# A change to a kernel

A Trainium2 kernel in raw Bass. Each change is traced through the code before it is run; then its result is given, and at the end why.

## The inputs

From the reference program:

~~~python
kernel_name = 'mk_xattn_ffn_d1_seqx_r4_383a61'
~~~

The reference program's inputs, by name, type and shape:

~~~text
x: float32 [1, 2048, 256]
ctx_768: float32 [1, 1601, 192]
mask_BxS2_bk0: bool [1, 1601]
L0_xattn_ln_x_g: float32 [192]
L0_xattn_ln_x_b: float32 [192]
L0_xattn_ln_l_g: float32 [256]
L0_xattn_ln_l_b: float32 [256]
L0_xattn_qn_g: float32 [64]
L0_xattn_kn_g: float32 [64]
L0_xattn_Wq: float32 [256, 256]
L0_xattn_Wkv: float32 [512, 192]
L0_xattn_Wlkv: float32 [512, 256]
L0_xattn_Wo: float32 [256, 256]
L0_xattn_bo: float32 [256]
L0_ffn_router_w: float32 [8, 256]
L0_ffn_w13: float32 [8, 256, 1024]
L0_ffn_w2: float32 [8, 512, 256]
~~~

## The kernel

This version passes the check below. Parts that the changes do not touch are left out, as marked.

~~~python
import concourse.bass as bass
from concourse import mybir
from contextlib import ExitStack
F32 = mybir.dt.float32
F32R = mybir.dt.float32r
I32 = mybir.dt.int32
U8 = mybir.dt.uint8
ALU = mybir.AluOpType
ACT = mybir.ActivationFunctionType
AX = mybir.AxisListType.X
P = 128
TOK, DIM = 2048, 256
CTX, CIN = 1601, 192
H, D = 4, 64
E, I = 8, 512
NT = TOK // P
NC = -(-CTX // P)
NK = NC + NT
KEYS = NK * P
A = D + 2
QB = 4
QW = QB * P
NB = NT // QB
UNITS = H * NB
NP = (NK + 1) // 2
NPT = 4
NG = -(-KEYS // 512)
PIECE = KEYS // NG
assert PIECE * NG == KEYS
NM = QB * NG
ROWS = 2 * TOK
BLK = P
# ... lines 33 to 42 stand in the diff
RMS_EPS = 1e-8
class Step:
    def __init__(self, i, off):
        self.i, self.off = i, off
    @property
    def v(self):
        return self.off if self.i is None else 2 * self.i + self.off
    @property
    def half(self):
# ... lines 52 to 66 left out
class Unit:
    def __init__(self, b, h):
# ... lines 69 to 71 left out
        self.last = self.u == UNITS - 1
        self.fin = b > 0
        self.tile = QB * (b - 1) + h
        self.pairs = self.u // 2
        self.next_h = (h + 1) % H
        self.next_b = b + (h + 1) // H
def run_units(body):
    for b in range(NB):
        for h in range(H):
            body(Unit(b, h))
def after(eng, s, n):
    if n:
        eng.wait_ge(s, n)
# ... lines 85 to 91 stand in the diff
    def bank(name, n=1, at=stack):
        return at.enter_context(nc.psum_tensor(name, [P, n, 512], F32))
    with stack:
        names = {}
        def sem(name):
            if name not in names:
# ... lines 98 to 111 stand in the diff
        knat = sb("knat", [P, 2, H, A], at=pro)
        xn = sb("xn", [P, 2, DIM], at=pro)
        pro.close()
        acc_d = sb("acc_d", [P, 2, QW], at=pro)
        acc_p = sb("acc_p", [P, 2, QW], at=pro)
        oT_a = sb("oT_a", [P, QW], at=pro)
        on = sb("on", [P, QB, 2 * D], at=pro)
        x2 = sb("x2", [P, DIM], at=pro)
        x3 = sb("x3", [P, DIM], at=pro)
        pro.close()
        xg = sb("xg", [P, 2, DIM])
        xTe = sb("xTe", [P, 2, 2, 2, P], F32R)
        hs = sb("hs", [P, I])
        hTe = sb("hTe", [P, 2, I // P, P], F32R)
        ysb = sb("ysb", [P, 2, DIM])
        big = ExitStack()
        S1 = sb("S1", [P, H, KEYS], F32R, at=big)
        S2 = sb("S2", [P, H, KEYS], F32R, at=big)
        QT = sb("QT", [P, 2, TOK], at=big)
# ... lines 131 to 134 left out
        top = ExitStack()
        V = sb("V", [P, NK, DIM], at=top)
        t0 = ExitStack()
        wl = sb("wl", [P, 2, 3 * DIM], at=t0)
        wc = sb("wc", [P, 2, 2 * DIM], at=t0)
        xT = sb("xT", [P, 2, 2, P], at=t0)
        qn = sb("qn", [P, 2, DIM], at=t0)
        m_u8 = sb("m_u8", [P, NC], U8, at=t0)
        gcol = sb("gcol", [P, 2], at=t0)
        gT = sb("gT", [P, 1], at=t0)
        mvs = sb("mvs", [P, NK, 2], at=t0)
        st6 = sb("st6", [P, NK, 6], at=t0)
        rsd = sb("rsd", [P, NK], at=t0)
        sda = sb("sda", [P, NK], at=t0)
        va = sb("va", [P, NK], at=t0)
        ss = sb("ss", [P, 2 * H], at=t0)
# ... lines 151 to 173 stand in the diff
        x2t = sb("x2t", [P, QB, DIM], at=t2)
        x3t = sb("x3t", [P, QB, DIM], at=t2)
        x3Tt = sb("x3Tt", [P, QB, 2, P], at=t2)
        st2t = sb("st2t", [P, QB, 6], at=t2)
        mv2t = sb("mv2t", [P, QB, 2], at=t2)
        sd2t = sb("sd2t", [P, QB], at=t2)
        rs2t = sb("rs2t", [P, QB], at=t2)
        zrow = sb("zrow", [P, DIM], at=t2)
# ... lines 182 to 213 left out
        t2.close()
        big.close()
        W = sb("W", [P, E, 2, EW], F32R)
        ph = ExitStack()
# ... lines 218 to 222 left out
        ph.close()
# ... lines 224 to 227 left out
        ph.close()
        bFY = [bank(f"bFY{i}", at=ph) for i in range(QB)]
# ... lines 230 to 232 left out
        ph.close()
# ... lines 234 to 238 left out
        ph.close()
# ... lines 240 to 242 left out
        def heads(ap, lo=0, n=D):
            return ap.rearrange("p (h d) -> p h d", h=ap.shape[1] // n)
        @block.sync
        def _(sp):
            for n, (lo, hi) in enumerate(CTX_LOADS):
                sp.dma_start(ctxt[:, lo:hi, :], ctx_in[lo * P:hi * P, :].rearrange("(t p) d -> p t d", p=P))\
                    .then_inc(sem(f"ctx_in{n}"), 16)
            sp.wait_ge(sem("ctx_pad"), 1)
            sp.dma_start(ctxt[0:CTX - (NC - 1) * P, NC - 1, :], ctx_in[(NC - 1) * P:CTX, :])\
                .then_inc(sem("ctx_in_l"), 16)
            sp.dma_start(V[:, NC:NK, :], x.rearrange("(t p) d -> p t d", p=P)).then_inc(sem("x_in"), 16)
            sp.dma_start(wl[:], w_lat.rearrange("(k p) n -> p k n", p=P)).then_inc(sem("wl_in"), 16)
# ... lines 255 to 299 stand in the diff
            for i in range(QB):
                sp.wait_ge(sem("x2"), NF + i + 1)
                sp.dma_start(ot[NF + i, :, :], x2t[:, i, :]).then_inc(sem("ox_t"), 16)
                sp.wait_ge(sem("x3"), NF + i + 1)
                sp.dma_start(xlt[NF + i, :, :], x3t[:, i, :]).then_inc(sem("ol_t"), 16)
            sp.wait_ge(sem("zrow"), 1)
            sp.dma_start(out[TOK:TOK + BLK, :], zrow[:]).then_inc(sem("pad_out"), 16)
            sp.wait_ge(sem("ox"), 16 * NF)
            sp.wait_ge(sem("ol"), 16 * NF)
            sp.wait_ge(sem("ox_t"), 16 * QB)
            sp.wait_ge(sem("ol_t"), 16 * QB)
            sp.wait_ge(sem("pad_out"), 16)
# ... lines 312 to 327 stand in the diff
                pool.sem_inc(sem("pool_held"), 1)
            pool.memset(ident[:], 0.0).then_inc(sem("id0"), 1)
            pool.memset(ctxt[:, NC - 1, :], 0.0).then_inc(sem("ctx_pad"), 1)
            pool.memset(mcol[:], 0.0).then_inc(sem("mc0"), 1)
            pool.wait_ge(sem("id0"), 1)
            pool.affine_select(out=ident[:], in_=ident[:], compare_op=ALU.not_equal, fill=1.0, base=0,
                               pattern=[[-1, P]], channel_multiplier=1).then_inc(sem("ident"), 1)
            pool.memset(knat[:, :, :, D:D + 1], -1.0).then_inc(sem("kn0"), 1)
# ... lines 336 to 338 left out
            pool.wait_ge(sem("kn0"), 1)
            pool.memset(S2[D:P, :, :].bitcast(F32), 0.0).then_inc(sem("s20"), 1)
            pool.wait_ge(sem("s20"), 1)
            def k_mask(t):
                if not (t.i is None and t.off < 2):
                    pool.wait_ge(sem("kT_mm"), t.v - 1)
                pool.wait_ge(sem("mcol"), 1)
                held()
# ... lines 347 to 360 stand in the diff
                if n == 0:
                    after(pool, sem("zm"), w.u)
                else:
                    pool.wait_ge(sem("z_p"), NZ * w.u + n)
                pool.wait_ge(sem("exp"), NP * w.u + max(p, q) + 1)
                one = acc_p[:] if p < 0 else PT[:, p % NPT, :, :]
                pool.tensor_tensor(acc_p[:], one, PT[:, q % NPT, :, :], ALU.add).then_inc(sem("z_p"), 1)
            def z_merge(w):
                pool.wait_ge(sem("z_p"), NZ * w.u + NZ)
                pool.wait_ge(sem("z_d"), len(DVE_SUMS) * w.u + len(DVE_SUMS))
# ... lines 371 to 379 stand in the diff
                z_merge(w)
            pool.wait_ge(sem("c_bo"), 16)
            run_units(unit)
            pool.wait_ge(sem("pv"), NP * UNITS)
            NF = NT - QB
            for i in range(QB):
                pool.wait_ge(sem(f"xin_t{i}"), 16)
                pool.tensor_tensor(x2t[:, i, :], x2t[:, i, :], bob[:], ALU.add).then_inc(sem("xb"), 1)
            pool.iota(iot_i[:], pattern=[[1, P]], base=0, channel_multiplier=0).then_inc(sem("iota"), 1)
            pool.iota(tid_i[:], pattern=[[P, NT]], base=1, channel_multiplier=1).then_inc(sem("iota"), 1)
            pool.iota(pc_i[:], pattern=[[0, 1]], base=TOK + 1, channel_multiplier=1).then_inc(sem("iota"), 1)
            pool.memset(ones[:], 1.0).then_inc(sem("ones"), 1)
            pool.memset(U[:], 1.0).then_inc(sem("u0"), 1)
            pool.wait_ge(sem("u0"), 1)
# ... lines 394 to 404 stand in the diff
                if not (s.i is None and s.off < 2):
                    pool.wait_ge(sem("xTe_mm"), s.v - 1)
                    pool.wait_ge(sem(f"g_in{s.par}"), 16 * s.half)
                held()
                pool.tensor_copy(ring_g[:, s.par:s.par + 1], gidx[:, bass.ds(s.v, 1)]).then_inc(sem("rg"), 1)
                pool.wait_ge(sem("rg"), s.v + 1)
                held()
                pool.indirect_dma_start(xg[:, s.par, :], None, xln_d,
                                        bass.IndirectOffsetOnAxis(ap=ring_g[:, s.par:s.par + 1], axis=0))\
                    .then_inc(sem(f"g_in{s.par}"), 16)
            def scatter(s):
                pool.wait_ge(sem("ysb"), s.v + 1)
                if not (s.i is None and s.off < 2):
                    pool.wait_ge(sem(f"add{s.par}"), 16 * s.half)
# ... lines 419 to 421 left out
                if not (s.i is None and s.off < 1):
                    b = s.back(1)
                    pool.wait_ge(sem(f"add{b.par}"), 16 * b.half + 16)
# ... lines 425 to 438 left out
        def _(act):
# ... lines 440 to 442 left out
            for n, (g, w) in enumerate(gains):
                for k in range(2):
                    r = min(P, w - k * P)
                    act.dma_start(cols[0:r, 2 * n + k:2 * n + k + 1],
                                  g[k * P:k * P + r].rearrange("(p a) -> p a", a=1)).then_inc(sem("cols"), 16)
            for n, g in enumerate((qn_g, kn_g)):
                for k in range(2):
                    act.dma_start(gcol[k * D:(k + 1) * D, n:n + 1], g.rearrange("(p a) -> p a", a=1))\
# ... lines 451 to 457 left out
            def pro(s, b, c, q=0):
# ... lines 459 to 467 left out
                if c:
                    c_ = s.back(4)
                    act.wait_ge(sem("kT_mm"), c_.v + 1)
                    act.copy(S2[0:A, :, bass.ds(c_.v * P, P)], kT).then_inc(sem("s2"), 1)
                if b:
                    act.wait_ge(sem("v_mm"), t.v + 1)
                    act.copy(V[:, bass.ds(t.v, 1), :].rearrange("p a d -> p (a d)"), bV[t.par][:, 0, 0:DIM])\
                        .then_inc(sem("v_cp"), 1)
                if q:
# ... lines 477 to 479 left out
                    if not b:
                        act.wait_ge(sem("v_cp"), NK)
                    act.activation(QT[:, :, bass.ds(q_.v * P, P)],
                                   bV[s.par][:, 0, DIM:2 * DIM].rearrange("p (k c) -> p k c", k=2),
                                   ACT.Identity, scale=gT[:, 0:1]).then_inc(sem("qT"), 1)
                if b:
                    lo = 0 if b == 'l' else H
                    act.wait_ge(sem("ss"), t.v + 1)
                    act.activation(nrm[:, lo:2 * H], ss[:, lo:2 * H], ACT.Sqrt, scale=1.0 / D)\
                        .then_inc(sem("nrm"), 1)
                if c:
                    act.wait_ge(sem("s2"), c_.v + 1)
                    act.copy(S1[0:D, :, bass.ds(c_.v * P, P)],
                             S2[0:D, :, bass.ds(c_.v * P, P)].bitcast(F32)).then_inc(sem("s1"), 1)
            def lat_sd():
                act.wait_ge(sem("bn"), NK)
                act.activation(sda[:, NC:NK], mvs[:, NC:NK, 1], ACT.Sqrt, bias=eps[:, 0:1]).then_inc(sem("sd_l"), 1)
                act.wait_ge(sem("v2"), 1)
                act.activation(sda[:, NC:NK], va[:, NC:NK], ACT.Sqrt, bias=eps[:, 0:1]).then_inc(sem("sd_l"), 1)
# ... lines 499 to 502 left out
            for lo, hi, a in ((LAT_AT + 2, NC + 2, ('c', 1)), (NC + 2, NC + 5, ('l', 1)),
                              (NC + 5, NK + 2, ('l', 1, 1)), (NK + 2, NK + 4, (0, 1, 1)), (NK + 4, NK + 5, (0, 0, 1))):
                run_steps(act, lo, hi, lambda s, a=a: pro(s, *a))
            act.wait_ge(sem("klo"), NK)
            act.wait_ge(sem("qT"), NT)
            act.wait_ge(sem("q20"), 1)
            def q_hi(v, h, b):
                k, lo = h // 2, h % 2 * D
                act.copy(Q2[0:D, h % 2, :], QT[lo:lo + D, k, b * QW:(b + 1) * QW]).then_inc(sem("q2"), 1)
            def q_hi_1(v, h, b):
                k, lo = h // 2, h % 2 * D
                act.copy(Q1[D:2 * D, h % 2, :], QT[lo:lo + D, k, b * QW:(b + 1) * QW]).then_inc(sem("q1h"), 1)
            def c_row(v, par):
                act.wait_ge(sem("cT_mm"), v + 1)
                act.copy(Q2[D:D + 1, par, :], bT[0:1, 0, :]).then_inc(sem("c_row"), 1)
            def o_copy(n):
                act.wait_ge(sem("pv"), NP * n)
                if n > 1:
                    act.wait_ge(sem("oT_a"), n - 1)
                act.copy(oT_a[:], bPV[:, 0, :]).then_inc(sem("o_cp"), 1)
            def heads_T(w):
                act.wait_ge(sem("oT_mm"), w.pairs)
                k, b = (0, w.b) if w.h else (1, w.b - 1)
                act.copy(QT[:, k, b * QW:(b + 1) * QW], bT[:, 0, :]).then_inc(sem("oT"), 1)
            def pt_free(w, p):
                old = p - NPT if p >= NPT else max(q for q in range(NP) if q % NPT == p)
                n = w.u if p >= NPT else w.u - 1
                act.wait_ge(sem("pv"), NP * n + old + 1)
                for name, sums in (("z_p", POOL_SUMS), ("z_d", DVE_SUMS)):
                    for m, pair in enumerate(sums):
                        if old in pair:
                            act.wait_ge(sem(name), len(sums) * n + m + 1)
            def sd(t, to, mv):
# ... lines 536 to 541 stand in the diff
                    after(act, sem("s_mm"), NP * u)
                    q_hi(v, w.next_h, w.next_b)
                if not w.first:
                    o_copy(u)
                for p in range(NP):
                    n = 2 if 2 * p + 1 < NK else 1
                    act.wait_ge(sem("s_mm"), NP * u + p + 1)
                    if not (w.first and p < NPT):
                        pt_free(w, p)
# ... lines 551 to 556 stand in the diff
                        sd(w.tile, sd2[:], mv2[:])
                    if p == X3T_AT and w.fin:
# ... lines 559 to 576 stand in the diff
            for i in range(QB + 1):
                if i < QB:
                    sd(NF + i, sd2t[:, i:i + 1], mv2t[:, i, :])
                if not i:
                    continue
                act.wait_ge(sem("x3T_mm"), NF + i)
                k, at = i - 1, (i - 1) // 2 * DIM
                act.copy(x3Tt[:, k, :, :], bFX[k % 2][:, 0, at:at + DIM].rearrange("p (k c) -> p k c", k=2))\
# ... lines 585 to 594 stand in the diff
                    act.wait_ge(sem("hT_mm"), t.v + 1)
                    if not (t.i is None and t.off < 1):
                        act.wait_ge(sem("y_e"), t.v)
                    act.copy(hTe[:, 0, :, :], bH[:, 0, :].rearrange("p (k c) -> p k c", k=I // P))\
                        .then_inc(sem("hhi"), 1)
                if g:
                    t = s.back(1)
                    act.wait_ge(sem("g_mm"), t.v + 1)
# ... lines 603 to 605 left out
                if x_:
# ... lines 607 to 609 left out
                    act.copy(xTe[:, s.par, 0, :, :], bXe[:, 0, 0:DIM].rearrange("p (k c) -> p k c", k=2))\
# ... lines 611 to 614 left out
        def _(dve):
# ... lines 616 to 623 left out
            def stats(src, t):
                dve.bn_stats(st6[:, t, :], src).then_inc(sem("bn0"), 1)
# ... lines 626 to 629 left out
            for n, (lo, hi) in enumerate(CTX_LOADS):
# ... lines 631 to 638 left out
            def apply(t, kind):
                src = ctxt[:, t.v, :] if kind == 'c' else V[:, t.v, :]
                w = CIN if kind == 'c' else DIM
                if not (t.i is None and t.off < 2):
                    dve.wait_ge(sem("xT_mm"), t.v - 1)
                dve.tensor_scalar(xn[:, t.par, 0:w], src, mvs[:, t.v, 0:1], rsd[:, bass.ds(t.v, 1)],
                                  ALU.subtract, ALU.mult).then_inc(sem("ln"), 1)
            def pro(s, a, ln, b, c):
                if a:
# ... lines 648 to 650 left out
                    for k in range(2):
                        r = P if (k == 0 or a == 'l') else CIN - P
                        g0 = 0 if a == 'c' else 4
                        dve.tensor_scalar(xT[0:r, s.par, k, :], bX[s.par][0:r, 0, k * P:(k + 1) * P],
                                          cols[0:r, g0 + k:g0 + k + 1], cols[0:r, g0 + 2 + k:g0 + 3 + k],
# ... lines 656 to 658 left out
                if b:
# ... lines 660 to 662 left out
                    dve.tensor_reduce(ss[:, lo:2 * H], heads(bSq[:, 0, lo * D:2 * DIM]), AX, ALU.add)\
                        .then_inc(sem("ss"), 1)
                if c:
                    c_ = s.back(4)
                    dve.wait_ge(sem("s2"), c_.v + 1)
                    dve.tensor_tensor(S1[D:2 * D, :, bass.ds(c_.v * P, P)],
                                      bK[0:D, 0, :].rearrange("p (h c) -> p h c", h=H),
                                      S2[0:D, :, bass.ds(c_.v * P, P)].bitcast(F32), ALU.subtract)\
                        .then_inc(sem("klo"), 1)
                if b:
# ... lines 673 to 678 left out
                    if b == 'l':
# ... lines 680 to 682 left out
                        dve.tensor_tensor(heads(qn[:, t.par, :]), heads(bA[t.par][:, 0, 0:DIM]),
                                          rn[:, 0:H].unsqueeze(2).to_broadcast([P, H, D]), ALU.mult)\
# ... lines 685 to 687 left out
                    dve.tensor_tensor(knat[:, t.par, :, 0:D], heads(bA[t.par][:, 0, DIM:2 * DIM]),
                                      rn[:, H:2 * H].unsqueeze(2).to_broadcast([P, H, D]), ALU.mult)\
# ... lines 690 to 693 left out
            NF = NC - 1
            link(dve.tensor_scalar(mcol[:, 0:NF], m_u8[:, 0:NF], -1.0, BIG, ALU.add, ALU.mult))
            link(dve.memset(mcol[:, NF:NC], -BIG))
            dve.tensor_scalar(mcol[0:CTX - NF * P, NF:NC], m_u8[0:CTX - NF * P, NF:NC], -1.0, BIG, ALU.add, ALU.mult)\
                .then_inc(sem("mcol"), 1)
# ... lines 699 to 701 left out
            dve.wait_ge(sem("cols"), 128)
# ... lines 703 to 709 left out
            aggregate(NC, NK)
            run_steps(dve, LAT_AT + 1, LAT_AT + 2, lambda s: pro(s, 'c', 'c', 'c', 1))
            L = slice(NC, NK)
# ... lines 713 to 717 left out
            link(dve.reciprocal(va[:, L], sda[:, L]))
            link(dve.tensor_tensor(rsd[:, L], rsd[:, L], va[:, L], ALU.mult))
            for lo, hi, a in ((LAT_AT + 2, NC - 1, ('c', 'c', 'c', 1)), (NC - 1, NC, ('c', 'l', 'c', 1)),
                              (NC, NC + 2, ('l', 'l', 'c', 1)), (NC + 2, NC + 4, ('l', 'l', 'l', 1)), (NC + 4, NK - 1, ('l', 'l', 'l', 1)),
                              (NK - 1, NK, ('l', 0, 'l', 1)), (NK, NK + 2, (0, 0, 'l', 1)),
                              (NK + 2, NK + 4, (0, 0, 0, 1))):
                run_steps(dve, lo, hi, lambda s, a=a: pro(s, *a))
            dve.wait_ge(sem("qT"), NT)
# ... lines 726 to 734 stand in the diff
            for q in range(2):
                dve.tensor_copy(twin[q * D:(q + 1) * D, :], ident[q * D:(q + 1) * D, q * D:(q + 1) * D])\
                    .then_inc(sem("twin"), 1)
            dve.memset(onec[:], 1.0).then_inc(sem("twin"), 1)
            def q_lo(v, h, b):
                k, lo = h // 2, h % 2 * D
                hi = Q1[D:2 * D, 1, :] if h % 2 else Q2[0:D, 0, :]
                dve.wait_ge(sem("q2"), v + 1)
                dve.wait_ge(sem("q1h"), v + 1)
                dve.tensor_tensor(Q1[0:D, h % 2, :], QT[lo:lo + D, k, b * QW:(b + 1) * QW], hi.bitcast(F32),
                                  ALU.subtract).then_inc(sem("q_lo"), 1)
            def piece(v, k, banks):
                i, g = divmod(k, NG)
                dve.wait_ge(sem("m_mm"), NM * v + k + 1)
                dve.tensor_reduce(mpart[:, i, g:g + 1], banks[k % len(banks)][:, 0:PIECE], AX, ALU.max)\
                    .then_inc(sem("m_red"), 1)
            def maxima(v):
                dve.wait_ge(sem("m_red"), NM * v + NM)
                after(dve, sem("cT_mm"), v)
                dve.tensor_reduce(cmax[:], mpart[:], AX, ALU.max).then_inc(sem("cmax"), 1)
            def o_out(n, h, gone):
                dve.wait_ge(sem("oT_a"), n)
                o = bT[:, 0, 0:QB * (D + 1)].rearrange("p (i d) -> p i d", i=QB)
                dve.reciprocal(orec[:], o[:, :, D]).then_inc(sem("orec"), 1)
                dve.wait_ge(sem("orec"), n)
                if h % 2 == 0:
                    after(dve, sem("oT_mm"), gone)
                at = h % 2 * D
                dve.tensor_tensor(on[:, :, at:at + D], o[:, :, 0:D],
                                  orec[:].unsqueeze(2).to_broadcast([P, QB, D]), ALU.mult).then_inc(sem("o_ev"), 1)
            ND = len(DVE_SUMS)
            def z_sum(w, n):
                p, q = DVE_SUMS[n]
                m = 2 if 2 * q + 1 < NK else 1
                if n:
                    dve.wait_ge(sem("z_d"), ND * w.u + n)
                else:
                    after(dve, sem("oT_a"), w.u)
                dve.wait_ge(sem("exp"), NP * w.u + max(p, q) + 1)
                one = acc_d[:, 0:m, :] if p < 0 else PT[:, p % NPT, 0:m, :]
                dve.tensor_tensor(acc_d[:, 0:m, :], one, PT[:, q % NPT, 0:m, :], ALU.add).then_inc(sem("z_d"), 1)
            def stats2(t, x_, y, st, mv):
                dve.wait_ge(sem("xb"), t + 1)
                dve.wait_ge(sem("y_mm"), t + 1)
                dve.tensor_tensor(x_, x_, y, ALU.add).then_inc(sem("x2"), 1)
                dve.wait_ge(sem("x2"), t + 1)
                dve.bn_stats(st, x_).then_inc(sem("st2"), 1)
                dve.wait_ge(sem("st2"), t + 1)
                dve.bn_aggr(mv, st).then_inc(sem("mv2"), 1)
            def norm(t, x_, o, mv, sd, rs):
                dve.wait_ge(sem("sd2"), t + 1)
                dve.reciprocal(rs, sd).then_inc(sem("rs2"), 1)
                dve.wait_ge(sem("rs2"), t + 1)
                dve.tensor_scalar(o, x_, mv[:, 0:1], rs, ALU.subtract, ALU.mult).then_inc(sem("x3"), 1)
            def unit(w):
                u, v, t = w.u, w.u + 1, w.tile
                k = 0
                for p in range(NP):
                    if p == OUT_AT and not w.first:
# ... lines 794 to 800 stand in the diff
                    if p == LG_AT + 1 and w.fin:
                        dve.wait_ge(sem("lg_mm"), t + 1)
                        dve.tensor_copy(lg[:, t, :], bT[:, 0, 0:E]).then_inc(sem("lg"), 1)
                    if not w.last:
                        for _ in range(sum(PIECES[p])):
                            piece(v, k, M_BANKS)
                            k += 1
                        if p == 1:
# ... lines 809 to 818 left out
            o_out(UNITS, H - 1, None)
            NF = NT - QB
# ... lines 821 to 826 left out
            for i in range(QB + 1):
                if i < QB:
                    stats2(NF + i, x2t[:, i, :], bFY[i][:, 0, 0:DIM], st2t[:, i, :], mv2t[:, i, :])
                if i:
                    k = i - 1
                    norm(NF + k, x2t[:, k, :], x3t[:, k, :], mv2t[:, k, :], sd2t[:, k:k + 1], rs2t[:, k:k + 1])
            dve.wait_ge(sem("lg_mm"), NT)
            dve.tensor_copy(lg[:, NF:NT, :].rearrange("p t e -> p (t e)"), bL[:, 0, 0:QB * E]).then_inc(sem("lg"), QB)
# ... lines 835 to 838 left out
            dve.tensor_tensor(rb[:], lg[:], over_e(sm[:]), ALU.subtract).then_inc(sem("r_sh"), 1)
# ... lines 840 to 879 left out
            link(dve.tensor_tensor(st128[:], cs[:, c, :], nb[:], ALU.subtract))
            link(dve.tensor_scalar(st128[:], st128[:], float(P), None, ALU.mult))
            link(dve.tensor_tensor(a_[:], a_[:], tot[:], ALU.subtract))
# ... lines 883 to 894 left out
            link(dve.tensor_tensor(mov[:, :, 1, :], G[:, :, 0:NBLK], G[:, :, 1:NBLK + 1], ALU.subtract))
# ... lines 896 to 921 left out
            def ffn(s, x_, g, h):
                if h:
                    t = s.back(2)
                    dve.wait_ge(sem("hhi"), t.v + 1)
                    dve.tensor_tensor(hTe[:, 1, :, :], bH[:, 0, :].rearrange("p (k c) -> p k c", k=I // P),
                                      hTe[:, 0, :, :].bitcast(F32), ALU.subtract).then_inc(sem("hlo"), 1)
# ... lines 928 to 932 left out
                if x_:
                    dve.wait_ge(sem("xhi"), s.v + 1)
                    dve.tensor_tensor(xTe[:, s.par, 1, :, :],
                                      bXe[:, 0, 0:DIM].rearrange("p (k c) -> p k c", k=2),
                                      xTe[:, s.par, 0, :, :].bitcast(F32), ALU.subtract).then_inc(sem("xlo"), 1)
                if h:
                    t = s.back(2)
                    dve.wait_ge(sem("y_e"), t.v + 1)
                    if not (t.i is None and t.off < 2):
                        dve.wait_ge(sem(f"add{t.par}"), 16 * t.half)
# ... lines 943 to 947 left out
        def _(pe):
            pe.wait_ge(sem("ident"), 1)
            def pro(s, c, a, b, q=0):
# ... lines 951 to 969 left out
                if q:
# ... lines 971 to 973 left out
                    if not (q_.i is None and q_.off < 2):
                        pe.wait_ge(sem("qT"), q_.v - 1)
                    if not b:
                        pe.wait_ge(sem("v_cp"), NK)
# ... lines 978 to 986 left out
                if c:
# ... lines 988 to 990 left out
                    if not (t.i is None and t.off < 1):
                        pe.wait_ge(sem("s2"), t.v)
                        pe.wait_ge(sem("klo"), t.v)
# ... lines 994 to 1004 left out
            for lo, hi, a in ((NC, NC + 1, ('c', 'l', 'c')), (NC + 1, NC + 3, ('c', 'l', 'l')),
                              (NC + 3, NC + 4, ('l', 'l', 'l')), (NC + 4, NC + 6, ('l', 'l', 'l', 1)), (NC + 6, NK, ('l', 'l', 'l', 1)),
                              (NK, NK + 1, ('l', 0, 'l', 1)), (NK + 1, NK + 3, ('l', 0, 0, 1)),
                              (NK + 3, NK + 4, (0, 0, 0, 1))):
                run_steps(pe, lo, hi, lambda s, a=a: pro(s, *a))
            def piece(v, h, k, banks):
                i, g = divmod(k, NG)
# ... lines 1012 to 1017 left out
            def c_T(v):
                pe.wait_ge(sem("cmax"), v + 1)
                for i in range(QB):
                    last = pe.transpose(bT[0:1, 0, i * P:(i + 1) * P], cmax[:, i:i + 1], ident[:])
                last.then_inc(sem("cT_mm"), 1)
            def o_T(n):
                pe.wait_ge(sem("o_cp"), n)
                pe.wait_ge(sem("zs"), n)
                for i in range(QB):
                    at = i * (D + 1)
                    pe.matmul(bT[:, 0, at:at + D], oT_a[:, i * P:(i + 1) * P], twin[:], start=True, stop=True)
                    last = pe.matmul(bT[:, 0, at + D:at + D + 1], acc_d[:, 0, i * P:(i + 1) * P], onec[:],
                                     start=True, stop=True)
                last.then_inc(sem("oT_a"), 1)
            def heads_T():
                for i in range(QB):
# ... lines 1034 to 1039 left out
            def x3_T(t, dst, src):
                pe.wait_ge(sem("x3"), t + 1)
                for k in range(2):
                    last = pe.transpose(dst[:, k * P:(k + 1) * P], src[:, k * P:(k + 1) * P], ident[:])
                last.then_inc(sem("x3T_mm"), 1)
            def route(t, dst, src):
                pe.wait_ge(sem("x3T"), t + 1)
                for k in range(2):
                    last = pe.matmul(dst, src[:, k, :], rt[:, k, :], start=k == 0, stop=k == 1)
                last.then_inc(sem("lg_mm"), 1)
            pe.wait_ge(sem("klo"), NK)
            pe.wait_ge(sem("s1"), NK)
            pe.wait_ge(sem("v_cp"), NK)
            pe.wait_ge(sem("qT"), NT)
            pe.wait_ge(sem("twin"), 3)
# ... lines 1055 to 1060 left out
            def unit(w):
                u, v, t, h = w.u, w.u + 1, w.tile, w.h
                def scores(p):
                    g = NP * u + p
# ... lines 1065 to 1073 left out
                    for b, c in enumerate(range(2 * p, min(2 * p + 2, NK))):
# ... lines 1075 to 1078 left out
                def outputs(p):
                    if p == 0:
                        after(pe, sem("o_cp"), u)
                    pe.wait_ge(sem("exp"), NP * u + p + 1)
                    for b, c in enumerate(range(2 * p, min(2 * p + 2, NK))):
                        last = pe.matmul(bPV[b * D:(b + 1) * D, 0, :], V[:, c, h * D:(h + 1) * D],
                                         PT[:, p % NPT, b, :], start=c < 2, stop=c >= NK - 2, skip_group_check=True)
                    last.then_inc(sem("pv"), 1)
                def pieces(p, part):
                    n = sum(sum(x) for x in PIECES[:p]) + sum(PIECES[p][:part])
                    for m in range(0 if w.last else PIECES[p][part]):
                        piece(v, w.next_h, n + m, M_BANKS)
                for p in range(NP):
                    scores(p)
                    if p == OUT_AT and not w.first:
                        o_T(u)
                    if p == HEADS_AT and h % 2 == 0 and not w.first:
                        pe.wait_ge(sem("o_ev"), u)
                        heads_T()
                    if p == Y_AT and w.fin:
                        pe.wait_ge(sem("o_ev"), u)
                        pe.wait_ge(sem("oT"), w.pairs)
                        project(t, bT[:, 0, 0:DIM])
                    if p == X3T_AT and w.fin:
                        x3_T(t, bT[:, 0, DIM:2 * DIM], x3[:])
# ... lines 1104 to 1110 stand in the diff
                    if w.fin:
                        pe.wait_ge(sem("lg"), t + 1)
                    elif not w.first:
                        pe.wait_ge(sem("o_ev"), u)
# ... lines 1115 to 1122 stand in the diff
            heads_T()
            NF = NT - QB
            pe.wait_ge(sem("exp"), NP * UNITS)
            pe.wait_ge(sem("oT"), UNITS // 2)
            for i in range(QB):
                project(NF + i, bFY[i][:, 0, 0:DIM])
            pe.wait_ge(sem("m_red"), NM * UNITS)
            for i in range(QB):
                at = i // 2 * DIM
                x3_T(NF + i, bFX[i % 2][:, 0, at:at + DIM], x3t[:, i, :])
                if i:
                    route(NF + i - 1, bL[:, 0, (i - 1) * E:i * E], x3Tt[:, i - 1, :, :])
            route(NT - 1, bL[:, 0, (QB - 1) * E:QB * E], x3Tt[:, QB - 1, :, :])
# ... lines 1136 to 1156 left out
            def ffn(s, x_, g, h, eg, eh):
                if h:
                    tb = s.back(2)
                    pe.wait_ge(sem("hs"), tb.v + 1)
                    if not (tb.i is None and tb.off < 1):
                        pe.wait_ge(sem("hlo"), tb.v)
                    for k in range(I // P):
                        last = pe.transpose(bH[:, 0, k * P:(k + 1) * P], hs[:, k * P:(k + 1) * P], ident[:])
# ... lines 1165 to 1171 stand in the diff
                    for k in range(2):
                        last = three(bG[t.par][:, 0, :], xTe[:, t.par, 0, k, :], xTe[:, t.par, 1, k, :], W, eg,
                                     k * 2 * I, I, k == 0, k == 1)
                    last.then_inc(sem("g_mm"), 1)
                    for k in range(2):
                        last = three(bU[t.par][:, 0, :], xTe[:, t.par, 0, k, :], xTe[:, t.par, 1, k, :], W, eg,
                                     k * 2 * I + I, I, k == 0, k == 1)
                    last.then_inc(sem("u_mm"), 1)
                if x_:
                    pe.wait_ge(sem(f"g_in{s.par}"), 16 * s.half + 16)
# ... lines 1182 to 1186 left out
                if h:
# ... lines 1188 to 1190 left out
                    for k in range(I // P):
                        last = three(bY[:, 0, 0:DIM], hTe[:, 0, k, :], hTe[:, 1, k, :], W, eh,
                                     2 * 2 * I + k * DIM, DIM, k == 0, k == I // P - 1)
# ... lines 1194 to 1200 left out
            ffn(Step(None, 4), 1, 1, 1, e3, e2)
            with pe.Fori(0, (NBLK - 5) // 2) as i:
                eh, eg, en = experts(2 * i + 3)
                ffn(Step(i, 5), 1, 1, 1, eg, eh)
                ffn(Step(i, 6), 1, 1, 1, en, eg)
            eh, eg, _ = experts(NBLK - 2)
            ffn(Step(None, NBLK), 0, 1, 1, eg, eh)
            ffn(Step(None, NBLK + 1), 0, 0, 1, None, eg)
# ... lines 1209 to 1219 stand in the diff
def kernel(**inputs):
    import numpy as np
    import concourse.bacc as bacc
    from concourse.bass_utils import run_bass_kernel_spmd as run
    a = {k.replace("L0_xattn_", "").replace("L0_ffn_", ""): np.asarray(v) for k, v in inputs.items()}
    arrays = {
        "x": a["x"][0], "ctx_in": a["ctx_768"][0], "mask": a["mask_BxS2_bk0"][0],
        "ln_x_g": a["ln_x_g"], "ln_x_b": a["ln_x_b"], "ln_l_g": a["ln_l_g"], "ln_l_b": a["ln_l_b"],
        "qn_g": a["qn_g"], "kn_g": a["kn_g"],
        "w_lat": np.concatenate([a["Wq"], a["Wlkv"]], axis=0).T, "w_ctx": a["Wkv"].T,
        "wo_t": a["Wo"].T, "bo": a["bo"], "router_t": a["router_w"].T, "w13": a["w13"], "w2": a["w2"],
# ... lines 1231 to 1233 left out
    for name in arrays:
        arrays[name] = np.ascontiguousarray(arrays[name])
        args[name] = nc.dram_tensor(name, arrays[name].shape, mybir.dt.from_np(arrays[name].dtype),
                                    kind="ExternalInput").ap()
    args["out"] = nc.dram_tensor("out", [TOK + BLK, DIM], F32, kind="ExternalOutput").ap()
    build(nc, **args)
    r = run(nc, [arrays], core_ids=[0])
    return np.asarray(r.results[0]["out"])[0:TOK].reshape(1, TOK, DIM)
~~~

## The check

Each version is built for the chip and then run in the instruction-level simulator with its race detector on. The run must end, and the outputs must be finite and agree with the reference within bounds. A version can fail by a data race, a semaphore race, a deadlock, NaN or inf, wrong values, a read of memory that it has not written, or a refusal by the build. The simulator fills memory that was never written with NaN and refuses most reads of bytes that still belong to an earlier tile. The race detector takes semaphore waits and drains, with what follows from them, as order. Queue order serves between TensorE's matmuls and transposes, except in the row-tile case below; on another engine it does not order a compute instruction's write after an earlier compute instruction's read, whatever the distance. It also counts as data races, when nothing orders them, two engines on one PSUM bank and 32-partition quadrant, reads included; two matmuls from different row tiles of one tiling mode into one bank and quadrant; and two Pool instructions in which different Q7 cores both read or both write the same 16 partitions, the cores being counted from each operand's start partition. A wait on an engine's compute instruction covers its earlier compute instructions. Most reads of SBUF or PSUM bytes last written under another tensor's name are refused, padding included.

## Change 1, to the kernel above

~~~diff
--- before.py
+++ after.py
@@ -33,10 +33,9 @@
 NBLK = (ROWS - E) // BLK + E
 EW = (DIM // P) * 2 * I + (I // P) * DIM
 EARLY = 4
-WC = 512
+WC = 256
 NCH = EW // WC
-SC = 1024
-NSC = EW // SC
+SHARE = E * NCH // UNITS
 BIG = 1e30
 SCALE = D ** -0.5
 LN_EPS = 1e-5
@@ -85,7 +84,7 @@
 def build(nc, x, ctx_in, mask, ln_x_g, ln_x_b, ln_l_g, ln_l_b, qn_g, kn_g, w_lat, w_ctx, wo_t, bo,
           router_t, w13, w2, out):
     xln_d = nc.dram_tensor("xln_d", [TOK, DIM], F32, kind="Internal").ap()
-    wsp_d = nc.dram_tensor("wsp_d", [E - EARLY, 2, P, EW], F32, kind="Internal").ap()
+    wsp_d = nc.dram_tensor("wsp_d", [E, 2, P, EW], F32, kind="Internal").ap()
     stack = ExitStack()
     def sb(name, shape, dt=F32, at=stack):
         return at.enter_context(nc.sbuf_tensor(name, shape, dt))
@@ -98,14 +97,26 @@
                 names[name] = stack.enter_context(nc.semaphore(name))
             return names[name]
         ident = sb("ident", [P, P])
+        small = ExitStack()
+        mcol = sb("mcol", [P, NK], at=small)
+        cols = sb("cols", [P, 8], at=small)
+        small.close()
+        twin = sb("twin", [P, D], at=small)
+        onec = sb("onec", [P, 1], at=small)
+        mpart = sb("mpart", [P, QB, NG], at=small)
+        cmax = sb("cmax", [P, QB], at=small)
+        orec = sb("orec", [P, QB], at=small)
+        st2 = sb("st2", [P, 6], at=small)
+        mv2 = sb("mv2", [P, 2], at=small)
+        sd2 = sb("sd2", [P, 1], at=small)
+        rs2 = sb("rs2", [P, 1], at=small)
+        small.close()
         wtab = sb("wtab", [P, NBLK])
         gidx = sb("gidx", [P, NBLK], I32)
         sidx = sb("sidx", [P, NBLK], I32)
         eid = sb("eid", [P, NBLK], I32)
         ring_g = sb("ring_g", [P, 2], I32)
         ring_s = sb("ring_s", [P, 2], I32)
-        mcol = sb("mcol", [P, NK])
-        cols = sb("cols", [P, 8])
         eps = sb("eps", [P, 1])
         pro = ExitStack()
         ctxt = sb("ctxt", [P, NC, CIN], at=pro)
@@ -151,23 +162,14 @@
         nrm = sb("nrm", [P, 2 * H], at=t0)
         rn0 = sb("rn0", [P, 2 * H], at=t0)
         rn = sb("rn", [P, 2 * H], at=t0)
-        wraw = sb("wraw", [P, 2, WC], at=t0)
-        whi = sb("whi", [P, 2, WC], F32R, at=t0)
         t0.close()
         t1 = ExitStack()
         Q1 = sb("Q1", [P, 2, QW], F32R, at=t1)
         Q2 = sb("Q2", [P, 2, QW], F32R, at=t1)
         PT = sb("PT", [P, NPT, 2, QW], at=t1)
-        twin = sb("twin", [P, D], at=t1)
-        onec = sb("onec", [P, 1], at=t1)
-        mpart = sb("mpart", [P, QB, NG], at=t1)
-        cmax = sb("cmax", [P, QB], at=t1)
-        orec = sb("orec", [P, QB], at=t1)
         x3T = sb("x3T", [P, 2, P], at=t1)
-        st2 = sb("st2", [P, 6], at=t1)
-        mv2 = sb("mv2", [P, 2], at=t1)
-        sd2 = sb("sd2", [P, 1], at=t1)
-        rs2 = sb("rs2", [P, 1], at=t1)
+        wraw = sb("wraw", [P, 2, WC], at=t1)
+        whi = sb("whi", [P, WC], F32R, at=t1)
         t1.close()
         top.close()
         t2 = ExitStack()
@@ -255,45 +257,33 @@
             sp.dma_start(wot[:], wo_t.rearrange("(k p) n -> p k n", p=P)).then_inc(sem("c_wo"), 16)
             sp.dma_start(bob[:], bo.partition_broadcast(P)).then_inc(sem("c_bo"), 16)
             sp.dma_start(rt[:], router_t.rearrange("(k p) n -> p k n", p=P)).then_inc(sem("c_rt"), 16)
+            sp.wait_ge(sem("klo"), NK)
+            sp.wait_ge(sem("s1"), NK)
+            sp.wait_ge(sem("qT"), NT)
             N13 = (DIM // P) * 2 * I // WC
             def load(n):
-                e, ch = EARLY + n // NCH, n % NCH
-                dst = wraw[:, n % 2, :]
+                e, ch = n // NCH, n % NCH
                 if ch < N13:
                     k, c = divmod(ch * WC, 2 * I)
                     src = w13[e, k * P:(k + 1) * P, c:c + WC]
                 else:
-                    k = (ch - N13) * WC // DIM
-                    src = w2[e, k * P:(k + WC // DIM) * P, :].rearrange("(k p) n -> p k n", p=P)
-                    dst = dst.rearrange("p (k n) -> p k n", n=DIM)
-                sp.dma_start(dst, src).then_inc(sem(f"raw{n % 2}"), 16)
-            NSPL = (E - EARLY) * NCH
+                    src = w2[e, (ch - N13) * P:(ch - N13 + 1) * P, :]
+                sp.dma_start(wraw[:, n % 2, :], src).then_inc(sem(f"raw{n % 2}"), 16)
             load(0)
             load(1)
-            for n in range(NSPL):
+            for n in range(E * NCH):
+                e, c = n // NCH, n % NCH * WC
+                sp.wait_ge(sem("whi"), n + 1)
+                sp.dma_start(wsp_d[e, 0, :, c:c + WC], whi[:].bitcast(F32)).then_inc(sem("wst_h"), 16)
                 sp.wait_ge(sem("wsplit"), n + 1)
-                e, c = n // NCH, n % NCH * WC
-                sp.dma_start(wsp_d[e, 0, :, c:c + WC], whi[:, n % 2, :].bitcast(F32)).then_inc(sem(f"wst{n % 2}"), 16)
                 sp.dma_start(wsp_d[e, 1, :, c:c + WC], wraw[:, n % 2, :]).then_inc(sem(f"wst{n % 2}"), 16)
-                sp.wait_ge(sem(f"wst{n % 2}"), 32 * (n // 2) + 32)
-                if n + 2 < NSPL:
+                if n + 2 < E * NCH:
+                    sp.wait_ge(sem(f"wst{n % 2}"), 16 * (n // 2) + 16)
                     load(n + 2)
-            sp.wait_ge(sem("klo"), NK)
-            sp.wait_ge(sem("s1"), NK)
-            sp.wait_ge(sem("qT"), NT)
             xt = x.rearrange("(t p) d -> t p d", p=P)
             ot = out[0:TOK, :].rearrange("(t p) d -> t p d", p=P)
             xlt = xln_d.rearrange("(t p) d -> t p d", p=P)
             NF = NT - QB
-            for t in range(NF):
-                if t:
-                    sp.wait_ge(sem("ox"), 16 * t)
-                    sp.wait_ge(sem("x3"), t)
-                sp.dma_start(x2[:], xt[t, :, :]).then_inc(sem("xin"), 16)
-                sp.wait_ge(sem("x2"), t + 1)
-                sp.dma_start(ot[t, :, :], x2[:]).then_inc(sem("ox"), 16)
-                sp.wait_ge(sem("x3"), t + 1)
-                sp.dma_start(xlt[t, :, :], x3[:]).then_inc(sem("ol"), 16)
             sp.wait_ge(sem("pv"), NP * UNITS)
             for i in range(QB):
                 sp.dma_start(x2t[:, i, :], xt[NF + i, :, :]).then_inc(sem(f"xin_t{i}"), 16)
@@ -312,16 +302,15 @@
             sp.sem_inc(sem("rows_out"), 1)
             def load_w(e):
                 for half in range(2):
-                    sp.dma_start(W[:, e, half, :].bitcast(F32), wsp_d[e - EARLY, half, :, :]).then_inc(sem(f"we{e}"), 16)
+                    sp.dma_start(W[:, e, half, :].bitcast(F32), wsp_d[e, half, :, :]).then_inc(sem(f"we{e}"), 16)
             sp.wait_ge(sem("y_mm"), NT)
             load_w(EARLY)
             sp.wait_ge(sem("routed"), 1)
             for e in range(EARLY + 1, E):
                 load_w(e)
-            sp.wait_ge(sem("w_in"), NSC * EARLY)
-            for e in range(EARLY, E):
+            for e in range(E):
                 sp.wait_ge(sem(f"we{e}"), 32)
-                sp.sem_inc(sem("w_in"), NSC)
+                sp.sem_inc(sem("w_in"), 1)
         @block.gpsimd
         def _(pool):
             def held():
@@ -347,14 +336,6 @@
                 pool.tensor_copy(knat[:, t.par, :, D + 1], mcol[:, bass.ds(t.v, 1)].to_broadcast([P, H]))\
                     .then_inc(sem("kmask"), 1)
             run_steps(pool, 0, NC + 2, k_mask)
-            for n in range((E - EARLY) * NCH):
-                pool.wait_ge(sem(f"raw{n % 2}"), 16 * (n // 2) + 16)
-                if n >= 2:
-                    pool.wait_ge(sem(f"wst{n % 2}"), 32 * (n // 2))
-                pool.tensor_copy(whi[:, n % 2, :], wraw[:, n % 2, :]).then_inc(sem("whi"), 1)
-                pool.wait_ge(sem("whi"), n + 1)
-                pool.tensor_tensor(wraw[:, n % 2, :].bitcast(F32R), wraw[:, n % 2, :],
-                                   whi[:, n % 2, :].bitcast(F32), ALU.subtract).then_inc(sem("wsplit"), 1)
             NZ = len(POOL_SUMS)
             def z_sum(w, n):
                 p, q = POOL_SUMS[n]
@@ -371,9 +352,15 @@
                 pool.tensor_tensor(acc_d[:], acc_d[:], acc_p[:], ALU.add).then_inc(sem("zm"), 1)
                 pool.wait_ge(sem("zm"), w.u + 1)
                 pool.tensor_tensor(acc_d[:, 0, :], acc_d[:, 0, :], acc_d[:, 1, :], ALU.add).then_inc(sem("zs"), 1)
+            def w_lo(n):
+                pool.wait_ge(sem("whi"), n + 1)
+                pool.tensor_tensor(wraw[:, n % 2, :].bitcast(F32R), wraw[:, n % 2, :], whi[:].bitcast(F32),
+                                   ALU.subtract).then_inc(sem("wsplit"), 1)
             def unit(w):
                 for n in range(NZ):
                     z_sum(w, n)
+                    if n < SHARE:
+                        w_lo(SHARE * w.u + n)
                     if n == XB_AT and w.fin:
                         pool.wait_ge(sem("xin"), 16 * w.tile + 16)
                         pool.tensor_tensor(x2[:], x2[:], bob[:], ALU.add).then_inc(sem("xb"), 1)
@@ -394,11 +381,6 @@
             pool.affine_select(out=U[:], in_=U[:], compare_op=ALU.is_gt, fill=0.0, base=0,
                                pattern=[[1, P]], channel_multiplier=-1).then_inc(sem("U"), 1)
             pool.memset(zrow[:], 0.0).then_inc(sem("zrow"), 1)
-            for n in range(EARLY * NSC):
-                e, c = n // NSC, n % NSC * SC
-                pool.wait_ge(sem("w_hi"), n + 1)
-                pool.tensor_tensor(W[:, e, 1, c:c + SC], W[:, e, 1, c:c + SC].bitcast(F32),
-                                   W[:, e, 0, c:c + SC].bitcast(F32), ALU.subtract).then_inc(sem("w_in"), 1)
             pool.wait_ge(sem("routed"), 1)
             pool.wait_ge(sem("rows_out"), 1)
             def gather(s):
@@ -536,6 +518,23 @@
                 act.wait_ge(sem("mv2"), t + 1)
                 after(act, sem("rs2"), t)
                 act.activation(to, mv[:, 1:2], ACT.Sqrt, bias=eps[:, 0:1]).then_inc(sem("sd2"), 1)
+            def w_hi(n):
+                act.wait_ge(sem(f"raw{n % 2}"), 16 * (n // 2) + 16)
+                after(act, sem("wst_h"), 16 * n)
+                after(act, sem("wsplit"), n)
+                act.copy(whi[:], wraw[:, n % 2, :]).then_inc(sem("whi"), 1)
+            xt = x.rearrange("(t p) d -> t p d", p=P)
+            ot = out[0:TOK, :].rearrange("(t p) d -> t p d", p=P)
+            xlt = xln_d.rearrange("(t p) d -> t p d", p=P)
+            def x_load(t):
+                after(act, sem("ox"), 16 * t)
+                after(act, sem("x3"), t)
+                act.dma_start(x2[:], xt[t, :, :]).then_inc(sem("xin"), 16)
+            def x_store(t):
+                act.wait_ge(sem("x2"), t + 1)
+                act.dma_start(ot[t, :, :], x2[:]).then_inc(sem("ox"), 16)
+                act.wait_ge(sem("x3"), t + 1)
+                act.dma_start(xlt[t, :, :], x3[:]).then_inc(sem("ol"), 16)
             def unit(w):
                 u, v = w.u, w.u + 1
                 if not w.last:
@@ -551,6 +550,10 @@
                     act.activation(PT[:, p % NPT, 0:n, :], bS[(w.h + p) % 2][:, 0:n, :], ACT.Exp).then_inc(sem("exp"), 1)
                     if p == 0 and not w.last:
                         q_hi_1(v, w.next_h, w.next_b)
+                    if p == 1 and w.fin:
+                        x_load(w.tile)
+                    if p in SPLIT_AT:
+                        w_hi(SHARE * u + SPLIT_AT.index(p))
                     if p == HEADS_AT and w.h % 2 == 0 and not w.first:
                         heads_T(w)
                     if p == SD_AT and w.fin:
@@ -559,18 +562,19 @@
                         act.wait_ge(sem("x3T_mm"), w.tile + 1)
                         after(act, sem("lg_mm"), w.tile)
                         act.copy(x3T[:], bT[:, 0, DIM:2 * DIM].rearrange("p (k c) -> p k c", k=2)).then_inc(sem("x3T"), 1)
+                        x_store(w.tile)
                 if not w.last:
                     c_row(v, w.next_h % 2)
             q_hi(0, 0, 0)
             q_hi_1(0, 0, 0)
             c_row(0, 0)
             run_units(unit)
-            N13 = (DIM // P) * 2 * I
+            act.wait_ge(sem("wst_h"), 16 * E * NCH)
+            for k in range(2):
+                act.wait_ge(sem(f"wst{k}"), 16 * E * NCH // 2)
             for e in range(EARLY):
-                act.dma_start(W[:, e, 1, 0:N13].bitcast(F32).rearrange("p (k n) -> p k n", k=DIM // P),
-                              w13[e, :, :].rearrange("(k p) n -> p k n", p=P)).then_inc(sem(f"raw_e{e}"), 16)
-                act.dma_start(W[:, e, 1, N13:EW].bitcast(F32).rearrange("p (k n) -> p k n", k=I // P),
-                              w2[e, :, :].rearrange("(k p) n -> p k n", p=P)).then_inc(sem(f"raw_e{e}"), 16)
+                for half in range(2):
+                    act.dma_start(W[:, e, half, :].bitcast(F32), wsp_d[e, half, :, :]).then_inc(sem(f"we{e}"), 16)
             o_copy(UNITS)
             heads_T(Unit(NB, 0))
             NF = NT - QB
@@ -585,10 +589,6 @@
                     .then_inc(sem("x3T"), 1)
             act.wait_ge(sem("r_sh"), 1)
             act.activation(ra[:], rb[:], ACT.Exp).then_inc(sem("r_ex"), 1)
-            for n in range(EARLY * NSC):
-                e, c = n // NSC, n % NSC * SC
-                act.wait_ge(sem(f"raw_e{e}"), 32)
-                act.copy(W[:, e, 0, c:c + SC], W[:, e, 1, c:c + SC].bitcast(F32)).then_inc(sem("w_hi"), 1)
             def ffn(s, x_, g, h):
                 if h:
                     t = s.back(2)
@@ -726,9 +726,6 @@
             dve.wait_ge(sem("s1"), NK)
             dve.wait_ge(sem("nrm"), NK)
             dve.wait_ge(sem("v_cp"), NK)
-            dve.wait_ge(sem("wsplit"), (E - EARLY) * NCH)
-            for j in range(2):
-                dve.wait_ge(sem(f"wst{j}"), (E - EARLY) * NCH // 2 * 32)
             link(dve.memset(Q2[D:P, :, :].bitcast(F32), 0.0))
             dve.memset(Q2[D:D + 2, :, :].bitcast(F32), 1.0).then_inc(sem("q20"), 1)
             dve.wait_ge(sem("ident"), 1)
@@ -794,7 +791,7 @@
                         o_out(u, (w.h - 1) % H, w.pairs)
                     if p == Y_AT and w.fin:
                         stats2(t, x2[:], bT[:, 0, 0:DIM], st2[:], mv2[:])
-                    if p == SD_AT + 1 and w.fin:
+                    if p == X3_AT and w.fin:
                         after(dve, sem("ol"), 16 * t)
                         after(dve, sem("x3T_mm"), t)
                         norm(t, x2[:], x3[:], mv2[:], sd2[:], rs2[:])
@@ -1104,7 +1101,8 @@
                     if p == LG_AT and w.fin:
                         route(t, bT[:, 0, 0:E], x3T)
                     pieces(p, 0)
-                    if p >= 2:
+                    if p % 2 and p > 1:
+                        outputs(p - 3)
                         outputs(p - 2)
                     pieces(p, 1)
                 if not w.last:
@@ -1115,8 +1113,8 @@
                         if h % 2 == 0:
                             pe.wait_ge(sem("oT"), w.pairs)
                     c_T(v)
-                outputs(NP - 2)
-                outputs(NP - 1)
+                for p in range(NP - 3, NP):
+                    outputs(p)
             run_units(unit)
             o_T(UNITS)
             pe.wait_ge(sem("o_ev"), UNITS)
@@ -1165,7 +1163,7 @@
                     last.then_inc(sem("hT_mm"), 1)
                 if g:
                     t = s.back(1)
-                    pe.wait_ge(sem("w_in"), NSC * eg + NSC)
+                    pe.wait_ge(sem("w_in"), eg + 1)
                     pe.wait_ge(sem("xlo"), t.v + 1)
                     if not (t.i is None and t.off < 2):
                         pe.wait_ge(sem("hs"), t.v - 1)
@@ -1209,11 +1207,12 @@
 CTX_LOADS = ((0, 2), (2, NC - 1))
 OHR = 4
 LAT_AT = 6
-PIECES = ((0, 1), (2, 0)) + ((2, 1),) * 3 + ((1, 1), (2, 1), (1, 1), (2, 1)) + ((1, 1),) * 5 + ((0, 0),)
-OUT_AT, HEADS_AT, Y_AT, SD_AT, X3T_AT, LG_AT = 5, 7, 8, 9, 11, 12
+PIECES = ((1, 0), (2, 0)) + ((1, 0), (2, 2)) * 5 + ((2, 0), (2, 0), (0, 0))
+OUT_AT, HEADS_AT, Y_AT, SD_AT, X3_AT, X3T_AT, LG_AT = 5, 7, 8, 9, 10, 11, 12
 XB_AT = 2
-POOL_SUMS = ((0, 1),) + tuple((-1, p) for p in range(2, 12))
-DVE_SUMS = ((12, 13), (-1, 14))
+SPLIT_AT = (1, 3, 5, 7, 9, 11)
+POOL_SUMS = ((0, 1),) + tuple((-1, p) for p in range(2, 11))
+DVE_SUMS = ((11, 12), (-1, 13), (-1, 14))
 assert sum(sum(x) for x in PIECES) == NM and len(PIECES) == NP
 FFN_SEGMENTS = ((0, 1, (1, 0, 0)), (1, 2, (1, 1, 0)), (2, NBLK, (1, 1, 1)), (NBLK, NBLK + 1, (0, 1, 1)),
                 (NBLK + 1, NBLK + 2, (0, 0, 1)))
~~~

### Trace

1. The diff, hunk by hunk.
 - Constants: WC 512 to 256, SC and NSC go, SHARE is new.
 - `wsp_d` grows to E experts.
 - `mcol`/`cols` and `twin`, `onec`, `mpart`, `cmax`, `orec`, `st2`, `mv2`, `sd2`, `rs2` share one area, `small`.
 - `wraw` and a single-slot `whi` move from t0 to t1.
 - SP: the load/store loop now covers all E experts, behind waits on `klo`, `s1`, `qT`; the x2/x3 loop goes; `load_w` index and `w_in` count change.
 - Pool: the prologue split loop and the tail subtract loop go; `w_lo` is added inside `unit`.
 - Act: `w_hi`, `x_load` and `x_store` are added; experts 0 to 3 are loaded from `wsp_d`; the tail copy loop goes.
 - DVE: the waits on `wsplit` and `wst` go; the norm moves to X3_AT.
 - PE: `outputs` run in pairs at odd p; the tail issues three; the `w_in` threshold is eg + 1.
 - Tables: PIECES, SPLIT_AT, POOL_SUMS, DVE_SUMS.

2. Counts. NT = 16, NC = 13, NK = 29, NP = 15, UNITS = 16, KEYS = 3712, NG = 8, NM = 32. EW = 2·1024 + 4·256 = 3072, so NCH = 12 and SHARE = 96/16 = 6, which is the length of SPLIT_AT. PIECES sums to 1 + 2 + 5·5 + 4 = 32 over 2 + 10 + 3 = 15 entries. Both asserts hold. POOL_SUMS has 10 entries and DVE_SUMS has 3.

3. The `small` area: may `twin` overwrite a live `mcol`? `twin` is written by DVE after its waits on `qT`, `s1` and `nrm`. `mcol` is read by Pool's k_mask, whose `knat` feeds the PE transposes behind `kT_mm`, then `s2`, then `s1`. DVE's wait on `s1` at NK therefore follows every k_mask. `cols` is read only by DVE itself, and its outputs feed the same chain. That overlap closes. t1 gains 3072 bytes and loses the 460 bytes that moved; lines 131 to 134 and others are left out, so the SBUF total cannot be formed here.

4. The `wraw`/`whi` slots in t1. For n = 0: load(0) gives `raw0` = 16; `w_hi(0)` waits 16, copies, `whi` = 1; `w_lo(0)` waits `whi` 1, subtracts in place, `wsplit` = 1; SP stores both. For n = 1, `w_hi(1)` waits `wst_h` 16 and `wsplit` 1, so the single `whi` slot is free. load(2) waits `wst0` 16. The last chunk, n = 95, follows the same pattern. The ring is sound in itself.

5. PE order of `outputs` against PT slots. NPT = 4, and exp(p) waits for `pv` of pair p − 4. At p = 3 PE issues outputs 0 and 1, at p = 5 outputs 2 and 3, at p = 13 outputs 10 and 11, and 12 to 14 follow the loop. exp(4) needs `pv` 1, issued after scores(3); exp(7) needs `pv` 4, issued at p = 5; exp(14) needs `pv` 11, issued at p = 13. No `pv` cycle shows.

6. Does Pool's interleaving of `w_lo` with `z_sum` fit the places where Act issues `w_hi`? Pool's order in a unit is `z_sum(w, n)` followed by `if n < SHARE: w_lo(SHARE * w.u + n)`. `w_lo` begins with `pool.wait_ge(sem("whi"), n + 1)`. `whi` is incremented only by Act's `w_hi`, issued by `if p in SPLIT_AT: w_hi(...)` after the exp of that p. Chunks 0 to 5 of a unit therefore appear after exp(1), exp(3), exp(5), exp(7), exp(9) and exp(11).

7. The opposite direction: Act runs `pt_free(w, p)` before exp(p). For p ≥ 4, old = p − 4, and where old lies in POOL_SUMS entry m it waits `z_p` ≥ 10u + m + 1. Entry 0 is (0, 1) and entry m is (−1, m + 1). The first unit, u = 0, by hand:
 - exp(5): old 1, m = 0, needs z_sum(0), which precedes every w_lo. Free.
 - exp(6): old 2, m = 1, needs z_sum(1), behind w_lo(0), fed at p = 1. Free.
 - exp(7): old 3, m = 2, behind w_lo(1), fed at p = 3. Free.
 - exp(8): old 4, m = 3, behind w_lo(2), fed at p = 5. Free.
 - exp(9): old 5, m = 4, behind w_lo(3), fed at p = 7. Free.
 - exp(10): old 6, m = 5, behind w_lo(4), fed at p = 9. Free.
 - exp(11): old 7, m = 6, needs `z_p` ≥ 7, that is z_sum(6), behind w_lo(5), fed at p = 11 only after exp(11).

8. Is the last entry really a cycle? Act stands in pt_free(11) at `act.wait_ge(sem(name), len(sums) * n + m + 1)` = `z_p` ≥ 7. Pool has finished z_sum(0) to z_sum(5), so `z_p` = 6, and stands in w_lo(5) at `whi` ≥ 6. Act has issued w_hi(0) to w_hi(4), so `whi` = 5; w_hi(5) comes later in Act's program. Only Pool's z_sum raises `z_p`, and only Act's w_hi raises `whi`. The guard `if not (w.first and p < NPT)` does not skip p = 11. Each wait heads its own engine's in-order stream, so neither is passed. The Trainium skill's page on hangs names an unsatisfiable set of semaphore waits as a usual cause. The cycle stands in unit 0 on every schedule.

9. Remaining places, briefly. The Act x2/x3 work: `x_load(t)` at p = 1 waits `ox` 16t and `x3` t; `x_store` follows X3T_AT = 11, after X3_AT = 10. These orders look consistent and begin only in block 1. `w_in` now rises once per expert in SP's order, matching eg + 1. The final Act loads wait for `wst_h` 1536 and for `wst0` and `wst1` at 768 each, the full counts. `SPLIT_AT` and `X3_AT` are module globals read at build time.

10. Weighing. The cycle of step 8 is certain and is met in the first unit, before any later value or race could matter. A rival that would come earlier is a space refusal at build, which the printed lines cannot show. The forecast is a hang, with Act held at exp(11) and Pool held at the sixth weight chunk.

Verdict before the run: it deadlocks (chance of passing: 4 in 100).

### Result

The version deadlocked.

~~~text
DeadlockException: Deadlock detected!
simulate(): machine quiescent with 44 timeline(s) still parked — deadlock:
  core 0 I-2124: parked on SemWait { wait: SyncWait { sync_type: semaphore, id: 155, ant_name: Some("z_p"), wait_mode: sem_ge_imm, wait_value: Some(7), wait_reg: None }, receive_overhead_ns: 8 }
  core 0 I-4557: parked on SemWait { wait: SyncWait { sync_type: semaphore, id: 229, ant_name: Some("m_mm"), wait_mode: sem_ge_imm, wait_value: Some(63), wait_reg: None }, receive_overhead_ns: 7 }
  core 0 I-6844: parked on SemWait { wait: SyncWait { sync_type: semaphore, id: 154, ant_name: Some("exp"), wait_mode: sem_ge_imm, wait_value: Some(12), wait_reg: None }, receive_overhead_ns: 29 }
[cut]
~~~

## Trying a fix

Steps 7 and 8 found this: `z_p` ≥ 7 is Act's wait at exp(11), while `m_mm` ≥ 63 is DVE's thirty-first piece and `exp` ≥ 12 is likely PE's, both downstream. Pool's `whi` wait is cut off. The repair puts `w_lo(5)` behind z_sum(6).

~~~diff
--- before.py
+++ after.py
@@ -360,6 +360,6 @@
                 for n in range(NZ):
                     z_sum(w, n)
-                    if n < SHARE:
-                        w_lo(SHARE * w.u + n)
+                    if 0 < n <= SHARE:
+                        w_lo(SHARE * w.u + n - 1)
                     if n == XB_AT and w.fin:
                         pool.wait_ge(sem("xin"), 16 * w.tile + 16)
~~~

Chunks 0 to 5 now follow z_sum(1) to z_sum(6). Thus exp(11) needs only `w_lo(4)`, fed at p = 9, and exp(12) needs `w_lo(5)`, fed at p = 11. Each `w_hi` finds the previous chunk's `wsplit` reachable, across units too. All 96 chunks remain and no bytes are added. The risk is a second fault in later units, in the left-out lines, or in the overlaid `small` area, which the first hang hid. Chance of passing: 84 in 100.

The patched version passed the check.

The run confirms, in the simulator and not on a chip, that the program ends and its outputs hold. The patch cures the fault: all six chunks of a unit stay in the `z_sum` loop. It gives up one place of lead, since each low part now waits for one more sum. Another place to mend is the last entry of `SPLIT_AT`: 10 in place of 11 would issue the sixth `w_hi` before exp(11).

## Why change 1 failed

The rule is the code's own: an engine's wait must not stand, in its program, before the increment that the other engine needs in order to satisfy that wait. Before the change, the weights of experts 4 to 7 were split in a Pool loop of their own, ahead of the units, and those of experts 0 to 3 in loops of Act and Pool behind the units. The first loop raised `whi` itself, and no chunk stood between two sums. A chip would hang too (not run): the Trainium skill's PSUM page calls the ScalarE and GpSimdE queues strict FIFO.

The trace in hindsight. The forecast of a hang was right. Steps 7 and 8 decided it, and they hold. Steps 3 and 4 rest partly on left-out lines: the use of `gcol` and other prologue tiles, and the placing of the areas. The result settles the doubt in step 10 about a space refusal, since the version was built and simulated. The pass of the patched version, which leaves those parts unchanged, settles for the simulator the overlays of steps 3 and 4 and the orders of steps 5 and 9.

To carry over. When work fed by one engine is interleaved into another engine's loop, write out for each item which step feeds it and which later item in that loop the feeder must already have, through to the last item, as the two paces here drift apart until they cross at the sixth chunk.
